# A change to a kernel

A Trainium2 kernel in raw Bass. Each change is traced through the code before it is run; then its result is given, and at the end why.

## The inputs

The reference program's inputs, by name, type and shape:

~~~text
x: float32 [8, 128, 128]
ctx_1024: float32 [8, 128, 128]
L0_attn_in_proj_w: float32 [512, 128]
L0_attn_conv_w: float32 [256, 1, 4]
L0_attn_conv_bias: float32 [256]
L0_attn_x_proj_w: float32 [40, 256]
L0_attn_dt_proj_w: float32 [256, 8]
L0_attn_dt_proj_bias: float32 [256]
L0_attn_A_log: float32 [256, 16]
L0_attn_D_skip: float32 [256]
L0_attn_convb_w: float32 [256, 1, 4]
L0_attn_convb_bias: float32 [256]
L0_attn_x_proj_b_w: float32 [40, 256]
L0_attn_dt_proj_b_w: float32 [256, 8]
L0_attn_dt_proj_b_bias: float32 [256]
L0_attn_A_b_log: float32 [256, 16]
L0_attn_D_b_skip: float32 [256]
L0_attn_out_proj_w: float32 [128, 256]
L0_xattn_Wq: float32 [128, 128]
L0_xattn_Wk: float32 [128, 128]
L0_xattn_Wv: float32 [128, 128]
L0_xattn_Wo: float32 [128, 128]
L0_ffn_gate_w: float32 [128, 8]
L0_ffn_w1: float32 [8, 128, 512]
L0_ffn_w2: float32 [8, 512, 128]
~~~

## The kernel

This version passes the check below. Parts that the changes do not touch are left out, as marked.

~~~python
from contextlib import ExitStack
import concourse.bass as bass
from concourse import mybir
F32 = mybir.dt.float32
BF16 = mybir.dt.bfloat16
U32 = mybir.dt.uint32
ALU = mybir.AluOpType
ACT = mybir.ActivationFunctionType
AX = mybir.AxisListType
P = 128
BANK = 512
EPS = 1e-5
def decoder_layer_kernel(nc, x, ctx_1024, in_proj_w, conv_w, conv_bias, x_proj_w, dt_proj_w, dt_proj_bias,
                         A_log, D_skip, convb_w, convb_bias, x_proj_b_w, dt_proj_b_w, dt_proj_b_bias,
                         A_b_log, D_b_skip, out_proj_w, Wq, Wk, Wv, Wo, gate_w, w1, w2, out):
    B, S, D = x.shape
    T = B * S
    TH = T // 2
    HB = B // 2
    DI = in_proj_w.shape[0] // 2
    NH = DI // P
    N = A_log.shape[1]
    R = dt_proj_w.shape[1]
    K = conv_w.shape[2]
    PAD = K - 1
    SP = S + 2 * PAD
    B3, C0, DT0 = 3 * N, 64, 96
    XM = DT0 + R
    VB = 6
    HEADS = 16
    DH = D // HEADS
    GH = 4
    CH = 8
    E = gate_w.shape[1]
    F = w1.shape[2]
    FC = F // P
    CAP = 160
    HC = CAP // 2
    SLOTS = E * CAP
    ST = SLOTS // P
    SCALE = float(DH) ** -0.5
    assert S == P and D == P and TH == BANK and NH == 2 and CH * S == 2 * BANK
    d_slots = nc.dram_tensor("dispatched_tokens", (SLOTS + T, D), F32).ap()
    d_expert = nc.dram_tensor("expert_outputs", (SLOTS + P, D), F32).ap()
    with ExitStack() as ctx:
        def sb(name, shape, dt=F32):
            return ctx.enter_context(nc.sbuf_tensor(name, shape, dt))
        def sem(name):
            return ctx.enter_context(nc.semaphore(name))
        bank = ctx.enter_context(nc.psum_tensor("bank", [P, 8, BANK], F32))
# ... lines 51 to 56 left out
        wqkvo = early[:, 512:1024].rearrange("p (n d) -> p n d", n=4)
        wout = early[:, 1024:1280]
        xproj = early[0:R + 2 * N, 1280:1792].rearrange("p (a d) -> p a d", a=2)
# ... lines 60 to 64 left out
        dtw = sb("dtw", [P, 2, NH, XM])
# ... lines 66 to 71 left out
        woutT = sb("woutT", [P, NH, D])
        xprojT = sb("xprojT", [P, 2, NH, XM])
        dtT = sb("dtT", [P, 2, NH, P])
        qkvoT = sb("qkvoT", [P, 4, D])
        diag_d = sb("diag_d", [P, 2, NH, P])
        sel = sb("sel", [B3, N, P], BF16)
        uT = sb("uT", [P, 2, NH, T])
# ... lines 79 to 86 left out
        delta = sb("delta", [P, 2, NH, T])
        du = uT
        arena = sb("arena", [P, 12, T])
        head_mask = sb("head_mask", [P, GH])
        k_maskT = sb("k_maskT", [P, B, GH, S])
        k_flat = k_maskT[:, :, :, :].rearrange("p b j k -> p (b j k)")
        v_ext = sb("v_ext", [P, B, HEADS, DH + 1])
        x1 = x_tok
        x2 = ctx_tok
        stats = sb("stats", [P, B, 6])
        moments = sb("moments", [P, B, 2])
        rstd = sb("rstd", [P, B])
        neg_half = sb("neg_half", [P, B])
        soft = [[(arena[:, 3 * h, :], arena[:, 3 * h + 1, :], arena[:, 3 * h + 2, :]) for h in range(NH)],
                [(k_flat[:, 2 * T * h:2 * T * h + T], k_flat[:, 2 * T * h + T:2 * T * h + 2 * T],
                  k_flat[:, 2 * T * h:2 * T * h + T]) for h in range(NH)]]
        rmax = sb("rmax", [P, 2, CH])
        rinv = sb("rinv", [P, HEADS])
        route = sb("route", [P, 3, B, E])
        route_b = sb("route_b", [P, 8, B])
        zeros = sb("zeros", [P, D])
# ... lines 108 to 117 left out
        ctxT = arena[:, 10, :]
        dA = [[arena[:, 2 * (g % 2) + h, :] for h in range(NH)] for g in range(2)]
        dBx = [[arena[:, 4 + 2 * (g % 2) + h, :] for h in range(NH)] for g in range(2)]
        hs = [[arena[:, 8 + 2 * (g % 2) + h, :] for h in range(NH)] for g in range(2)]
        rests = soft_t[0:2 * N, :]
        y_rest = arena[:, 0, 0:BANK]
        yzT = arena[:, 4:6, :]
        res1 = arena[:, 8, :].rearrange("p (b d) -> p b d", b=B)
        x1T = arena[:, 9, :]
        qT = arena[:, 10, :]
        prob = [arena[:, c, :].rearrange("p (h k) -> p h k", h=CH) for c in range(2)]
        probT = [arena[:, 2 + c, :].rearrange("p (h k) -> p h k", h=CH) for c in range(2)]
        attn = arena[:, 6, :].rearrange("p (b d) -> p b d", b=B)
        attnT = arena[:, 7, :].rearrange("p (b d) -> p b d", b=B)
        res2 = arena[:, 8, :].rearrange("p (b d) -> p b d", b=B)
        x2T = arena[:, 9, :]
        xe = arena[:, 0:2, :].rearrange("p a t -> p (a t)")[:, 0:SLOTS].rearrange("p (j d) -> p j d", j=ST)
# ... lines 135 to 142 left out
        def col(vec, h):
            return vec_cols[:, NH * vec + h:NH * vec + h + 1]
        x_in, win_in, small_in, wout_in = sem("x_in"), sem("win_in"), sem("small_in"), sem("wout_in")
        conv_w_in, small_gp_in = sem("conv_w_in"), sem("small_gp_in")
        ctx_in, attn_w_in, moe_w_in = sem("ctx_in"), sem("attn_w_in"), sem("moe_w_in")
# ... lines 148 to 150 left out
        ident_ok, consts_ok, dtw_ok, pads_ok = sem("ident_ok"), sem("consts_ok"), sem("dtw_ok"), sem("pads_ok")
# ... lines 152 to 157 left out
        dA_ok, dBx_ok, scanned = sem("dA_ok"), sem("dBx_ok"), sem("scanned")
        turned, acc_ok, part_ok, added = sem("turned"), sem("acc_ok"), sem("y_part_ok"), sem("added")
        var_ok, rstd_ok, x1_ok, x2_ok = sem("var_ok"), sem("rstd_ok"), sem("x1_ok"), sem("x2_ok")
        exp_ok = sem("exp_ok")
        gate_d, gate_exp, route_mask = sem("gate_shifted"), sem("gate_exp"), sem("route_mask")
        slots_ok, zero_ok, dispatched, xe_in = sem("slots_ok"), sem("zero_ok"), sem("dispatched"), sem("xe_in")
        eo_out, gathered, y_ok, stored = sem("eo_out"), sem("gathered"), sem("y_ok"), sem("stored")
        plan = [("xT0", 0), ("xT1", 1), ("winT", 2), ("wkT0", 3)]
        plan += [(f"xi{h}{th}", 2 * h + th) for h in range(NH) for th in range(2)]
        plan += [("u0_0", 4), ("u0_1", 5), ("xproj", 6), ("dtw", 7), ("wkT1", 0), ("woutT", 1), ("qkvo", 2)]
        plan += [("z00", 3), ("z01", 6), ("z10", 7), ("z11", 0), ("x0_0", 2), ("x0_1", 3), ("c0", 7)]
        plan += [(f"d0{h}{th}", 2 * h + th) for h in range(NH) for th in range(2)]
        plan += [("skip0_0", 7), ("skip0_1", 4), ("skip0_2", 5), ("y_rest", 6), ("u1_0", 0), ("u1_1", 1)]
# ... lines 171 to 175 left out
        plan += [("o0", 4), ("o1", 5), ("k0", 0), ("k1", 1), ("v0", 2), ("v1", 3)]
        plan += [("x1T0", 6), ("x1T1", 7), ("q0", 4), ("q1", 5)]
        plan += [("s0", 0, 2)]
        for i in range(1, 2 * B + 6):
            if i < 2 * B:
                plan += [(f"s{i}", 2 * (i % 2), 2)]
            if i <= 2 * B:
                plan += [(f"pT{i - 1}", 4, 2)]
            if i % 2 == 1 and 3 <= i < 2 * B + 3:
                plan += [(f"av{i // 2 - 1}", 6)]
            if i % 2 == 0 and 4 <= i < 2 * B + 4:
                plan += [(f"oT{i // 2 - 2}", 7)]
            if i % 2 == 1 and 5 <= i < 2 * B + 5:
                plan += [(f"wo{i // 2 - 2}", 7)]
        plan += [("x2T0", 4), ("x2T1", 5), ("logits", 6), ("count", 7), ("xeT0", 0), ("xeT1", 1), ("xeT2", 2)]
# ... lines 191 to 193 left out
        where, before, holder, uses = {}, {}, [None] * 8, [0] * 8
# ... lines 195 to 203 left out
        def wait_read(eng, name):
            i, n = where[name]
            eng.wait_ge(read[i], n + 1)
        def to_fill(pe, name):
            for old in before[name]:
                wait_read(pe, old)
            return bank[:, where[name][0], :]
        def filled(name, last):
            last.then_inc(full[where[name][0]], 1)
        def to_read(eng, name):
            i, n = where[name]
            eng.wait_ge(full[i], n + 1)
            return bank[:, i, :]
        def was_read(name, last):
            last.then_inc(read[where[name][0]], 1)
        SOFT_STEPS = ((9, 11), (10, 12), (13, 14), (14, 15))
        def half(th):
            return slice(TH * th, TH * th + TH)
        def group(g):
            return slice(HB * g, HB * g + HB)
        def tiles(ap, n):
            return ap.rearrange("p (a c) -> p a c", a=n)
# ... lines 226 to 263 left out
        def _(gp):
            steps = [0]
            def link(ins):
                steps[0] += 1
                ins.then_inc(pool, 1)
                gp.wait_ge(pool, steps[0])
# ... lines 270 to 278 left out
            gp.memset(xT[:, :, PAD + S:SP], 0.0).then_inc(pads_ok, 1)
            gp.memset(dtw[:, :, :, 0:DT0], 0.0).then_inc(dtw_ok, 1)
            gp.memset(xi[:, :, :, 0:PAD], 0.0).then_inc(pads_ok, 1)
            gp.memset(xi[:, :, :, PAD + S:SP], 0.0).then_inc(pads_ok, 1)
            gp.memset(xprojT[:, :, :, :], 0.0).then_inc(xpad_ok, 1)
            gp.memset(zeros[:, :], 0.0).then_inc(consts_ok, 1)
            gp.memset(v_ext[:, :, :, DH:DH + 1], 1.0).then_inc(consts_ok, 1)
            gp.memset(neg_half[:, :], -0.5).then_inc(consts_ok, 1)
            gp.memset(ones[:, :], 1.0).then_inc(consts_ok, 1)
            link(gp.memset(tri[:, :], 1.0))
            gp.affine_select(out=tri[:, :], in_=tri[:, :], compare_op=ALU.is_ge, fill=0.0, base=0,
                             pattern=[[1, P]], channel_multiplier=-1).then_inc(consts_ok, 1)
            gp.iota(rev_e[:, :, :], pattern=[[0, B], [-1, E]], base=E, channel_multiplier=0,
                    allow_small_or_imprecise_dtypes=True).then_inc(consts_ok, 1)
            gp.iota(dump[:, :], pattern=[[S, B]], base=SLOTS, channel_multiplier=1,
                    allow_small_or_imprecise_dtypes=True).then_inc(consts_ok, 1)
            def weigh_u(dr, h):
                gp.wait_ge(delta_ok, NH * dr + h + 1)
                for th in range(2):
                    wait_read(gp, f"u{dr}_{th}")
                gp.wait_ge(silu_ok, dr + 1)
                gp.wait_ge(u_used, dr + 1)
                gp.tensor_tensor(du[:, dr, h, :], delta[:, dr, h, :], uT[:, dr, h, :], ALU.mult).then_inc(du_ok, 1)
            def dbx_step(g, slot, dr, restarts=False):
                gp.wait_ge(b_sb, g + 1)
                for h in range(NH):
                    if not isinstance(g, int) or g >= 2:
                        gp.wait_ge(scanned, NH * (g - 2) + h + 1)
                    if restarts:
                        edge = (S - 1) * dr
                        link(gp.memset(tiles(dA[slot][h], B)[:, :, edge:edge + 1], 0.0))
                    gp.tensor_tensor(dBx[slot][h], du[:, dr, h, :], b_row[:, slot, :], ALU.mult).then_inc(dBx_ok, 1)
            for h in range(NH):
                weigh_u(0, h)
# ... lines 313 to 320 left out
            with gp.Fori(1, N // 2, 1) as i:
                for j in range(2):
                    dbx_step(N + 2 * i + j, j, 1)
            def rstds(norm):
                for g in range(2):
                    gp.wait_ge(var_ok, B * norm + HB * g + HB)
                    link(gp.tensor_scalar(rstd[:, group(g)], moments[:, group(g), 1], EPS, None, ALU.add))
                    gp.tensor_tensor(rstd[:, group(g)], rstd[:, group(g)], neg_half[:, group(g)],
                                     ALU.pow).then_inc(rstd_ok, 1)
            rstds(0)
            rstds(1)
            gp.wait_ge(zero_ok, 32)
            gp.wait_ge(slots_ok, 1)
            for b in range(B):
                gp.indirect_dma_start(d_slots, bass.IndirectOffsetOnAxis(slot_u[:, b:b + 1], 0),
                                      x2[:, b, :], None).then_inc(dispatched, 16)
            gp.wait_ge(slots_ok, 2)
            gp.wait_ge(eo_out, 16 * (E // 2))
# ... lines 339 to 343 left out
        def _(sc):
            def evacuate(name, dst, rearranged=lambda ap: ap, func=ACT.Copy, **how):
                was_read(name, sc.activation(dst, rearranged(to_read(sc, name)), func, **how))
            evacuate("xT1", xT[:, group(1), PAD:PAD + S], lambda ap: tiles(ap, HB))
# ... lines 348 to 354 left out
            def silu_u(dr):
                for th in range(2):
                    evacuate(f"u{dr}_{th}", uT[:, dr, 0, half(th)], func=ACT.Silu, bias=col(dr, 0))
                sc.wait_ge(conv_ok, dr + 1)
                sc.activation(uT[:, dr, 1, :], u_pre[:, dr, :], ACT.Silu, bias=col(dr, 1)).then_inc(silu_ok, 1)
            wait_read(sc, "xproj")
            silu_u(0)
            evacuate("qkvo", qkvoT[:, :, :], lambda ap: tiles(ap, 4))
            for h in range(NH):
                for th in range(2):
                    evacuate(f"z{h}{th}", szT[:, h, half(th)], func=ACT.Silu)
            def copy_rows(dr, th):
                sc.activation(rows[C0:XM, half(th)], to_read(sc, f"x{dr}_{th}")[C0:XM, :],
                              ACT.Copy).then_inc(dt_rows_ok, 1)
            def copy_c(dr):
                evacuate(f"c{dr}", c_col[:, dr, :, :], lambda ap: tiles(ap[:, 0:B * N], B))
            def abs_relu(dr, h, th):
                e, relu, _ = soft[dr][h]
                name = f"d{dr}{h}{th}"
                sc.activation(e[:, half(th)], to_read(sc, name), ACT.Abs, bias=col(2 + dr, h)).then_inc(act, 1)
                evacuate(name, relu[:, half(th)], func=ACT.Relu, bias=col(2 + dr, h))
            def exp_abs(dr, h):
                e = soft[dr][h][0]
                sc.wait_ge(act, 2 * NH * dr + 2 * h + 2)
                sc.activation(e, e, ACT.Exp, scale=-1.0).then_inc(soft_in, 1)
            def log_one_plus(dr, h):
                e, _, ln = soft[dr][h]
                sc.wait_ge(soft_in, 2 * NH * dr + NH)
                if dr:
                    sc.wait_ge(e_used, NH * dr + h + 1)
                sc.activation(ln, e, ACT.Ln, bias=1.0).then_inc(soft_in, 1)
# ... lines 386 to 398 left out
            def y_parts(g, n, slot, dr):
                sc.wait_ge(turned, 4 * g + 4)
                if not isinstance(g, int) or g >= 2:
                    sc.wait_ge(added, g - 1)
                for b in range(VB, B):
                    at = DI * (b - VB)
                    last = sc.activation(y_part[:, slot, at:at + DI], bank[:, 5, at:at + DI], ACT.Copy,
                                         scale=c_col[:, dr, b, bass.ds(n, 1)])
                last.then_inc(part_ok, 1)
            def scan_step(g, n, slot, dr):
                sc.wait_ge(b_bc, g + 1)
                if not isinstance(g, int) or g >= 2:
                    sc.wait_ge(dBx_ok, NH * (g - 1))
                sc.activation(b_row[:, slot, :], bank[:, 0:2, :].rearrange("p a t -> p (a t)"),
                              ACT.Copy).then_inc(b_sb, 1)
                inner = slice(1 - dr, S - dr)
                for h in range(NH):
                    if not isinstance(g, int) or g >= 2:
                        sc.wait_ge(scanned, NH * (g - 2) + h + 1)
                    sc.activation(tiles(dA[slot][h], B)[:, :, inner], tiles(delta[:, dr, h, :], B)[:, :, inner],
                                  ACT.Exp, scale=a_neg[:, dr, h, bass.ds(n, 1)]).then_inc(dA_ok, 1)
# ... lines 420 to 454 left out
                    last = sc.activation(k_maskT[:, group(g), j, :], src, ACT.Copy, scale=head_mask[:, j:j + 1])
                was_read(f"k{g}", last)
            for g in range(2):
                evacuate(f"v{g}", v_ext[:, group(g), :, 0:DH].rearrange("p b h e -> p (b h) e"),
                         lambda ap: tiles(ap, HB * HEADS))
            evacuate("x1T1", x1T[:, half(1)])
            for g in range(2):
                evacuate(f"q{g}", qT[:, half(g)])
            for i in range(2 * B + 1):
                if i < 2 * B:
                    wait_read(sc, f"s{i}")
                    sc.activation(prob[i % 2], prob[i % 2], ACT.Exp, scale=SCALE).then_inc(exp_ok, 1)
                if i >= 1:
                    c = i - 1
                    to_read(sc, f"pT{c}")
                    was_read(f"pT{c}", sc.activation(probT[c % 2].rearrange("p h k -> p (h k)"),
                                                     bank[:, 4:6, :].rearrange("p a t -> p (a t)"), ACT.Copy))
            evacuate("x2T1", x2T[:, half(1)])
            sc.wait_ge(gate_d, 1)
            sc.activation(route[:, 1, :, :], route[:, 0, :, :], ACT.Exp).then_inc(gate_exp, 1)
            evacuate("xeT0", xeT[:, 0:BANK])
            evacuate("xeT2", xeT[:, 2 * BANK:SLOTS], lambda ap: ap[:, 0:SLOTS - 2 * BANK])
# ... lines 477 to 484 left out
        def _(pe):
            def turn(dst, src):
                return pe.transpose(dst, src, ident[0:src.shape[0], 0:src.shape[0]])
            def turn_group(name, sources):
                dst = to_fill(pe, name)
                for n, src in enumerate(sources):
                    last = turn(dst[0:src.shape[1], src.shape[0] * n:src.shape[0] * (n + 1)], src)
                filled(name, last)
# ... lines 493 to 504 left out
            def project_in(name, c, th):
                dst = to_fill(pe, name)
                filled(name, pe.matmul(dst, winT[:, c, :], xT[:, group(th), PAD:PAD + S], start=True, stop=True))
# ... lines 508 to 510 left out
            def conv(dr):
                wait_read(pe, f"wkT{dr}")
                for th in range(2):
                    dst = to_fill(pe, f"u{dr}_{th}")
                    for k in range(K):
                        off = k if dr == 0 else 2 * PAD - k
                        last = pe.matmul(dst, wkT[:, dr, k, :], xT[:, group(th), off:off + S],
                                         start=(k == 0), stop=(k == K - 1))
                    filled(f"u{dr}_{th}", last)
# ... lines 520 to 522 left out
            RX = R + 2 * N
# ... lines 524 to 531 left out
            pe.wait_ge(wout_in, 16)
            turn_group("woutT", [wout[:, P * h:P * h + P] for h in range(NH)])
            pe.wait_ge(attn_w_in, 64)
            turn_group("qkvo", [wqkvo[:, n, :] for n in range(4)])
            for h in range(NH):
                for th in range(2):
                    project_in(f"z{h}{th}", NH + h, th)
            def project_rows(dr, th):
                wait_read(pe, f"u{dr}_{th}")
                pe.wait_ge(silu_ok, dr + 1)
                dst = to_fill(pe, f"x{dr}_{th}")
                for h in range(NH):
                    last = pe.matmul(dst[0:XM, :], xprojT[:, dr, h, :], uT[:, dr, h, half(th)],
                                     start=(h == 0), stop=(h == NH - 1))
                filled(f"x{dr}_{th}", last)
            def turn_c(dr):
                pe.wait_ge(dt_rows_ok, 2 * dr + 2)
                dst = to_fill(pe, f"c{dr}")
                for b in range(B):
                    last = pe.transpose(dst[:, N * b:N * b + N], rows[C0:C0 + N, S * b:S * b + S],
                                        ident[C0:C0 + N, C0:C0 + N])
                filled(f"c{dr}", last)
            def project_delta(dr, h, th):
                pe.wait_ge(dt_rows_ok, 2 * dr + th + 1)
                dst = to_fill(pe, f"d{dr}{h}{th}")
                filled(f"d{dr}{h}{th}", pe.matmul(dst, dtT[DT0:XM, dr, h, :], rows[DT0:XM, half(th)],
                                                  start=True, stop=True))
# ... lines 559 to 584 left out
            def to_all(dr, n, done):
                for th in range(2):
                    last = pe.matmul(bank[:, th, :], sel[:, bass.ds(n, 1), :].rearrange("p a m -> p (a m)"),
                                     parts[:, dr, half(th)], start=True, stop=True)
                last.then_inc(done, 1)
            def add_part(g, slot):
                pe.wait_ge(part_ok, g + 1)
                return pe.matmul(bank[:, 6, :], ident[:, :], y_part[:, slot, :], start=False, stop=False,
                                 skip_group_check=True)
# ... lines 594 to 653 left out
            for g in range(2):
                turn_group(f"ctxT{g}", [ctx_tok[:, b, :] for b in range(HB * g, HB * g + HB)])
            wait_read(pe, "woutT")
            for g in range(2):
                for h in range(NH):
# ... lines 659 to 666 left out
            for g in range(2):
                wait_read(pe, f"ctxT{g}")
                dst = to_fill(pe, f"k{g}")
                filled(f"k{g}", pe.matmul(dst, qkvoT[:, 1, :], ctxT[:, half(g)], start=True, stop=True))
            for g in range(2):
                dst = to_fill(pe, f"v{g}")
                for b in range(HB):
                    t0 = TH * g + S * b
                    last = pe.matmul(dst[:, D * b:D * b + D], ctxT[:, t0:t0 + S], qkvoT[:, 2, :],
                                     start=True, stop=True)
                filled(f"v{g}", last)
            for g in range(2):
                pe.wait_ge(x1_ok, HB * (g + 1))
                turn_group(f"x1T{g}", [x1[:, b, :] for b in range(HB * g, HB * g + HB)])
            for g in range(2):
                wait_read(pe, f"x1T{g}")
                dst = to_fill(pe, f"q{g}")
                filled(f"q{g}", pe.matmul(dst, qkvoT[:, 0, :], x1T[:, half(g)], start=True, stop=True))
            def scores(i):
                b, c = i // 2, i % 2
                to_fill(pe, f"s{i}")
                for g in (2 * c, 2 * c + 1):
                    rows = slice(32 * g, 32 * g + 32)
                    last = pe.matmul(bank[:, g, :], qT[rows, S * b:S * b + S],
                                     k_maskT[rows, b, :, :].rearrange("p j k -> p (j k)"), start=True, stop=True)
                filled(f"s{i}", last)
            def turn_probs(i):
                pe.wait_ge(exp_ok, i + 1)
                to_fill(pe, f"pT{i}")
                for h in range(CH):
                    last = turn(bank[:, 4 + h // 4, S * (h % 4):S * (h % 4) + S], prob[i % 2][:, h, :])
                filled(f"pT{i}", last)
            def weigh_values(i):
                b, c = i // 2, i % 2
                wait_read(pe, f"pT{i}")
                dst = to_fill(pe, f"av{b}")
                for h in range(CH * c, CH * c + CH):
                    last = pe.matmul(dst[:, (DH + 1) * h:(DH + 1) * (h + 1)], probT[c][:, h % CH, :],
                                     v_ext[:, b, h, :], start=True, stop=True)
                if c:
                    filled(f"av{b}", last)
            for g in range(2):
                wait_read(pe, f"q{g}")
                wait_read(pe, f"k{g}")
                wait_read(pe, f"v{g}")
            pe.wait_ge(consts_ok, 7)
            scores(0)
            for i in range(1, 2 * B + 6):
                if i < 2 * B:
                    scores(i)
                if i <= 2 * B:
                    turn_probs(i - 1)
                if 2 <= i <= 2 * B + 1:
                    weigh_values(i - 2)
                if i % 2 == 0 and 4 <= i < 2 * B + 4:
                    b = i // 2 - 2
                    wait_read(pe, f"av{b}")
                    turn_group(f"oT{b}", [attn[:, b, :]])
                if i % 2 == 1 and 5 <= i < 2 * B + 5:
                    b = i // 2 - 2
                    dst = to_fill(pe, f"wo{b}")
                    filled(f"wo{b}", pe.matmul(dst[:, 0:D], attnT[:, b, :], qkvoT[:, 3, :], start=True, stop=True))
            for g in range(2):
                pe.wait_ge(x2_ok, HB * (g + 1))
                turn_group(f"x2T{g}", [x2[:, b, :] for b in range(HB * g, HB * g + HB)])
            pe.wait_ge(moe_w_in, 48)
            dst = to_fill(pe, "logits")
            for b in range(B):
                wait_read(pe, f"x2T{b // HB}")
                last = pe.matmul(dst[:, E * b:E * b + E], x2T[:, S * b:S * b + S], gate[:, :], start=True, stop=True)
            filled("logits", last)
            pe.wait_ge(route_mask, 1)
            dst = to_fill(pe, "count")
            masks = route_mask_bf[:, :, :].rearrange("p b e -> p (b e)")
            pe.matmul(dst[:, 0:B * E], tri[:, :], masks, start=True, stop=False, skip_group_check=True)
# ... lines 742 to 768 left out
        def _(ve):
            steps = [0]
            def link(ins):
                steps[0] += 1
                ins.then_inc(dve, 1)
                ve.wait_ge(dve, steps[0])
            def evacuate(name, dst, rearranged=lambda ap: ap):
                was_read(name, ve.tensor_copy(dst, rearranged(to_read(ve, name))))
# ... lines 777 to 784 left out
            def conv(dr):
                pre = tiles(u_pre[:, dr, :], B)
                for k in range(K):
                    off = k if dr == 0 else 2 * PAD - k
                    src, tap = xi[:, 1, :, off:off + S], cw[:, dr, 1, k:k + 1]
                    if k == 0:
                        link(ve.tensor_scalar(pre, src, tap, None, ALU.mult))
                    else:
                        last = ve.scalar_tensor_tensor(pre, src, tap, pre, ALU.mult, ALU.add)
                        if k < K - 1:
                            link(last)
                last.then_inc(conv_ok, 1)
# ... lines 797 to 808 left out
            was_read("xproj", ve.tensor_copy(vec_cols[:, :], src[:, 256:256 + 6 * NH]))
            evacuate("wkT1", wkT[:, 1, :, :], lambda ap: tiles(ap, K))
            evacuate("woutT", woutT[:, :, :], lambda ap: tiles(ap[:, 0:NH * P], NH))
# ... lines 812 to 837 left out
            def log1p_rest(dr, h):
                e, relu, _ = soft[dr][h]
                ve.wait_ge(soft_in, 2 * NH * dr + h + 1)
                link(ve.tensor_scalar(soft_t[:, :], e, 1.0, -1.0, ALU.add, ALU.add))
                link(ve.tensor_tensor(soft_t[:, :], e, soft_t[:, :], ALU.subtract))
                ve.tensor_tensor(relu, relu, soft_t[:, :], ALU.add).then_inc(e_used, 1)
                ve.wait_ge(e_used, NH * dr + h + 1)
            def finish_delta(dr, h):
                _, relu, ln = soft[dr][h]
                ve.wait_ge(soft_in, 2 * NH * dr + NH + h + 1)
                ve.tensor_tensor(delta[:, dr, h, :], relu, ln, ALU.add).then_inc(delta_ok, 1)
# ... lines 849 to 858 left out
            def scan_step(g, slot, dr):
                for h in range(NH):
                    ve.wait_ge(dA_ok, NH * g + h + 1)
                    ve.wait_ge(dBx_ok, NH * g + h + 1)
                    if not isinstance(g, int) or g >= 2:
                        ve.wait_ge(turned, 4 * (g - 1))
                    o, a, v = hs[slot][h], dA[slot][h], dBx[slot][h]
                    if dr:
                        o, a, v = o[:, ::-1], a[:, ::-1], v[:, ::-1]
                    ve.tensor_tensor_scan(o, a, v, 0.0, ALU.mult, ALU.add).then_inc(scanned, 1)
            def sum_y(g, n, dr):
                for b in range(VB):
                    ve.wait_ge(turned, 4 * g + b // 2 + 1)
                    if isinstance(g, int) and g == 0:
                        wait_read(ve, f"skip0_{b // 2}")
                    else:
                        ve.wait_ge(acc_ok, VB * (g - 1) + b + 1)
                    at = DI * (b % 2)
                    ve.scalar_tensor_tensor(acc[:, b, :], bank[:, 2 + b // 2, at:at + DI],
                                            c_col[:, dr, b, bass.ds(n, 1)], acc[:, b, :],
                                            ALU.mult, ALU.add).then_inc(acc_ok, 1)
# ... lines 880 to 910 left out
            def moments_of(res, b):
                link(ve.bn_stats(stats[:, b, :], res[:, b, :]))
                ve.bn_aggr(moments[:, b, :], stats[:, b, :]).then_inc(var_ok, 1)
            def normalize(res, dst, norm, g, done):
                ve.wait_ge(rstd_ok, 2 * norm + g + 1)
                for b in range(HB * g, HB * g + HB):
                    ve.tensor_scalar(dst[:, b, :], res[:, b, :], moments[:, b, 0:1], rstd[:, b:b + 1],
                                     ALU.subtract, ALU.mult).then_inc(done, 1)
            for g in range(2):
                src = tiles(to_read(ve, f"o{g}"), HB)
# ... lines 921 to 927 left out
            def shift_scores(i):
                c = i % 2
                to_read(ve, f"s{i}")
                src = bank[:, 2 * c:2 * c + 2, :].rearrange("p a (j k) -> p (a j) k", j=GH)
                if i >= 2:
                    to_read(ve, f"pT{i - 2}")
                    wait_read(ve, f"s{i - 2}")
                link(ve.tensor_reduce(rmax[:, c, :], src, AX.X, ALU.max))
                was_read(f"s{i}", ve.tensor_tensor(prob[c], src, rmax[:, c, :].unsqueeze(2).to_broadcast([P, CH, S]),
                                                   ALU.subtract))
            def normalize_heads(b):
                o = to_read(ve, f"av{b}")[:, 0:HEADS * (DH + 1)].rearrange("p (h e) -> p h e", h=HEADS)
                link(ve.reciprocal(rinv[:, :].unsqueeze(2), o[:, :, DH:DH + 1]))
                was_read(f"av{b}", ve.tensor_tensor(
                    attn[:, b, :].rearrange("p (h e) -> p h e", h=HEADS), o[:, :, 0:DH],
                    rinv[:, :].unsqueeze(2).to_broadcast([P, HEADS, DH]), ALU.mult))
            for i in range(2 * B + 6):
                if i < 2 * B:
                    shift_scores(i)
                if i % 2 == 1 and 3 <= i < 2 * B + 3:
                    normalize_heads(i // 2 - 1)
                if i % 2 == 0 and 4 <= i < 2 * B + 4:
                    b = i // 2 - 2
                    evacuate(f"oT{b}", attnT[:, b, :], lambda ap: ap[:, 0:P])
                if i % 2 == 1 and 5 <= i < 2 * B + 5:
                    b = i // 2 - 2
                    src = to_read(ve, f"wo{b}")
                    was_read(f"wo{b}", ve.tensor_tensor(res2[:, b, :], src[:, 0:D], x1[:, b, :], ALU.add))
                    wait_read(ve, f"wo{b}")
                    moments_of(res2, b)
                if i == 2 * HB + 5:
                    normalize(res2, x2, 1, 0, x2_ok)
            normalize(res2, x2, 1, 1, x2_ok)
            evacuate("x2T0", x2T[:, half(0)])
            top, chosen, total, prob_top, place, fits, slot, take = (route_b[:, k, :] for k in range(8))
            def over_e(ap):
                return ap.unsqueeze(2).to_broadcast([P, B, E])
            logits = to_read(ve, "logits")[:, 0:B * E].rearrange("p (b e) -> p b e", b=B)
# ... lines 966 to 1000 left out
_INS = ["x", "ctx_1024", "L0_attn_in_proj_w", "L0_attn_conv_w", "L0_attn_conv_bias", "L0_attn_x_proj_w",
# ... lines 1002 to 1005 left out
def kernel(**inputs):
# ... lines 1007 to 1012 left out
    for name in _INS:
        a = _np.ascontiguousarray(inputs[name])
        arrays[f"in_{name}"] = a
        args.append(nc.dram_tensor(f"in_{name}", a.shape, _mybir.dt.from_np(a.dtype), kind="ExternalInput").ap())
    shape = inputs["x"].shape
    args.append(nc.dram_tensor("out_0", shape, _mybir.dt.from_np(_np.dtype("float32")), kind="ExternalOutput").ap())
# ... lines 1019 to 1022 left out
~~~

## The check

Each version is built for the chip and then run in the instruction-level simulator with its race detector on. The run must end, and the outputs must be finite and agree with the reference within bounds. A version can fail by a data race, a semaphore race, a deadlock, NaN or inf, wrong values, a read of memory that it has not written, or a refusal by the build. The simulator fills memory that was never written with NaN and refuses most reads of bytes that still belong to an earlier tile.

## Change 1, to the kernel above

~~~diff
--- before.py
+++ after.py
@@ -31,6 +31,7 @@
     DH = D // HEADS
     GH = 4
     CH = 8
+    LAST = 2 * B + 6
     E = gate_w.shape[1]
     F = w1.shape[2]
     FC = F // P
@@ -72,7 +73,8 @@
         woutT = sb("woutT", [P, NH, D])
         xprojT = sb("xprojT", [P, 2, NH, XM])
         dtT = sb("dtT", [P, 2, NH, P])
-        qkvoT = sb("qkvoT", [P, 4, D])
+        qkvT = sb("qkvT", [P, 3, D])
+        woT = sb("woT", [P, HEADS // GH, D])
         diag_d = sb("diag_d", [P, 2, NH, P])
         sel = sb("sel", [B3, N, P], BF16)
         uT = sb("uT", [P, 2, NH, T])
@@ -90,7 +92,7 @@
         head_mask = sb("head_mask", [P, GH])
         k_maskT = sb("k_maskT", [P, B, GH, S])
         k_flat = k_maskT[:, :, :, :].rearrange("p b j k -> p (b j k)")
-        v_ext = sb("v_ext", [P, B, HEADS, DH + 1])
+        v_pad = delta[:, :, :, :].rearrange("p a h t -> p (a h t)").rearrange("p (b h e) -> p b h e", b=B, h=HEADS)
         x1 = x_tok
         x2 = ctx_tok
         stats = sb("stats", [P, B, 6])
@@ -101,7 +103,7 @@
                 [(k_flat[:, 2 * T * h:2 * T * h + T], k_flat[:, 2 * T * h + T:2 * T * h + 2 * T],
                   k_flat[:, 2 * T * h:2 * T * h + T]) for h in range(NH)]]
         rmax = sb("rmax", [P, 2, CH])
-        rinv = sb("rinv", [P, HEADS])
+        rsum = sb("rsum", [P, 2, CH])
         route = sb("route", [P, 3, B, E])
         route_b = sb("route_b", [P, 8, B])
         zeros = sb("zeros", [P, D])
@@ -119,16 +121,16 @@
         dA = [[arena[:, 2 * (g % 2) + h, :] for h in range(NH)] for g in range(2)]
         dBx = [[arena[:, 4 + 2 * (g % 2) + h, :] for h in range(NH)] for g in range(2)]
         hs = [[arena[:, 8 + 2 * (g % 2) + h, :] for h in range(NH)] for g in range(2)]
+        wo_pad = arena[:, 11, 0:BANK].rearrange("p (h e) -> p h e", h=HEADS)
         rests = soft_t[0:2 * N, :]
         y_rest = arena[:, 0, 0:BANK]
-        yzT = arena[:, 4:6, :]
+        yzT = uT[:, 0, :, :]
         res1 = arena[:, 8, :].rearrange("p (b d) -> p b d", b=B)
         x1T = arena[:, 9, :]
         qT = arena[:, 10, :]
-        prob = [arena[:, c, :].rearrange("p (h k) -> p h k", h=CH) for c in range(2)]
-        probT = [arena[:, 2 + c, :].rearrange("p (h k) -> p h k", h=CH) for c in range(2)]
-        attn = arena[:, 6, :].rearrange("p (b d) -> p b d", b=B)
-        attnT = arena[:, 7, :].rearrange("p (b d) -> p b d", b=B)
+        prob = [arena[:, c, :].rearrange("p (h k) -> p h k", h=CH) for c in range(3)]
+        probT = [arena[:, 3 + c, :].rearrange("p (h k) -> p h k", h=CH) for c in range(2)]
+        outT = [arena[:, 6, BANK * c:BANK * c + BANK] for c in range(2)]
         res2 = arena[:, 8, :].rearrange("p (b d) -> p b d", b=B)
         x2T = arena[:, 9, :]
         xe = arena[:, 0:2, :].rearrange("p a t -> p (a t)")[:, 0:SLOTS].rearrange("p (j d) -> p j d", j=ST)
@@ -158,13 +160,15 @@
         dA_ok, dBx_ok, scanned = sem("dA_ok"), sem("dBx_ok"), sem("scanned")
         turned, acc_ok, part_ok, added = sem("turned"), sem("acc_ok"), sem("y_part_ok"), sem("added")
         var_ok, rstd_ok, x1_ok, x2_ok = sem("var_ok"), sem("rstd_ok"), sem("x1_ok"), sem("x2_ok")
-        exp_ok = sem("exp_ok")
+        exp_ok, sums_ok, prob_ok = sem("exp_ok"), sem("sums_ok"), sem("prob_ok")
+        av_half = sem("av_half")
+        wo_pad_ok, v_zero = sem("wo_pad_ok"), sem("v_zero")
         gate_d, gate_exp, route_mask = sem("gate_shifted"), sem("gate_exp"), sem("route_mask")
         slots_ok, zero_ok, dispatched, xe_in = sem("slots_ok"), sem("zero_ok"), sem("dispatched"), sem("xe_in")
         eo_out, gathered, y_ok, stored = sem("eo_out"), sem("gathered"), sem("y_ok"), sem("stored")
         plan = [("xT0", 0), ("xT1", 1), ("winT", 2), ("wkT0", 3)]
         plan += [(f"xi{h}{th}", 2 * h + th) for h in range(NH) for th in range(2)]
-        plan += [("u0_0", 4), ("u0_1", 5), ("xproj", 6), ("dtw", 7), ("wkT1", 0), ("woutT", 1), ("qkvo", 2)]
+        plan += [("u0_0", 4), ("u0_1", 5), ("xproj", 6), ("dtw", 7), ("wkT1", 0), ("woutT", 1), ("qkv", 2), ("woT", 4)]
         plan += [("z00", 3), ("z01", 6), ("z10", 7), ("z11", 0), ("x0_0", 2), ("x0_1", 3), ("c0", 7)]
         plan += [(f"d0{h}{th}", 2 * h + th) for h in range(NH) for th in range(2)]
         plan += [("skip0_0", 7), ("skip0_1", 4), ("skip0_2", 5), ("y_rest", 6), ("u1_0", 0), ("u1_1", 1)]
@@ -176,15 +180,13 @@
         plan += [("o0", 4), ("o1", 5), ("k0", 0), ("k1", 1), ("v0", 2), ("v1", 3)]
         plan += [("x1T0", 6), ("x1T1", 7), ("q0", 4), ("q1", 5)]
         plan += [("s0", 0, 2)]
-        for i in range(1, 2 * B + 6):
-            if i < 2 * B:
-                plan += [(f"s{i}", 2 * (i % 2), 2)]
-            if i <= 2 * B:
-                plan += [(f"pT{i - 1}", 4, 2)]
-            if i % 2 == 1 and 3 <= i < 2 * B + 3:
-                plan += [(f"av{i // 2 - 1}", 6)]
+        for i in range(LAST):
+            if i + 1 < 2 * B:
+                plan += [(f"s{i + 1}", 2 * ((i + 1) % 2), 2)]
+            if 2 <= i < 2 * B + 2:
+                plan += [(f"pT{i - 2}", 4, 2)]
             if i % 2 == 0 and 4 <= i < 2 * B + 4:
-                plan += [(f"oT{i // 2 - 2}", 7)]
+                plan += [(f"av{i // 2 - 2}", 6)]
             if i % 2 == 1 and 5 <= i < 2 * B + 5:
                 plan += [(f"wo{i // 2 - 2}", 7)]
         plan += [("x2T0", 4), ("x2T1", 5), ("logits", 6), ("count", 7), ("xeT0", 0), ("xeT1", 1), ("xeT2", 2)]
@@ -281,8 +283,10 @@
             gp.memset(xi[:, :, :, 0:PAD], 0.0).then_inc(pads_ok, 1)
             gp.memset(xi[:, :, :, PAD + S:SP], 0.0).then_inc(pads_ok, 1)
             gp.memset(xprojT[:, :, :, :], 0.0).then_inc(xpad_ok, 1)
+            link(gp.memset(wo_pad, 0.0))
+            gp.wait_ge(attn_w_in, 64)
+            gp.tensor_copy(wo_pad[:, :, 0:DH], wqkvo[:, 3, :].rearrange("p (h e) -> p h e", h=HEADS)).then_inc(wo_pad_ok, 1)
             gp.memset(zeros[:, :], 0.0).then_inc(consts_ok, 1)
-            gp.memset(v_ext[:, :, :, DH:DH + 1], 1.0).then_inc(consts_ok, 1)
             gp.memset(neg_half[:, :], -0.5).then_inc(consts_ok, 1)
             gp.memset(ones[:, :], 1.0).then_inc(consts_ok, 1)
             link(gp.memset(tri[:, :], 1.0))
@@ -321,14 +325,24 @@
             with gp.Fori(1, N // 2, 1) as i:
                 for j in range(2):
                     dbx_step(N + 2 * i + j, j, 1)
+            def rstd_of(norm, g):
+                gp.wait_ge(var_ok, B * norm + HB * g + HB)
+                link(gp.tensor_scalar(rstd[:, group(g)], moments[:, group(g), 1], EPS, None, ALU.add))
+                gp.tensor_tensor(rstd[:, group(g)], rstd[:, group(g)], neg_half[:, group(g)],
+                                 ALU.pow).then_inc(rstd_ok, 1)
             def rstds(norm):
                 for g in range(2):
-                    gp.wait_ge(var_ok, B * norm + HB * g + HB)
-                    link(gp.tensor_scalar(rstd[:, group(g)], moments[:, group(g), 1], EPS, None, ALU.add))
-                    gp.tensor_tensor(rstd[:, group(g)], rstd[:, group(g)], neg_half[:, group(g)],
-                                     ALU.pow).then_inc(rstd_ok, 1)
+                    rstd_of(norm, g)
+            gp.wait_ge(dA_ok, NH * 2 * N)
+            gp.memset(v_pad[:, :, :, DH:32], 0.0).then_inc(v_zero, 1)
             rstds(0)
-            rstds(1)
+            for i in range(2 * B):
+                if i == 2 * HB + 6:
+                    rstd_of(1, 0)
+                gp.wait_ge(sums_ok, i + 1)
+                gp.tensor_tensor(prob[i % 3], prob[i % 3], rsum[:, i % 2, :].unsqueeze(2).to_broadcast([P, CH, S]),
+                                 ALU.mult).then_inc(prob_ok, 1)
+            rstd_of(1, 1)
             gp.wait_ge(zero_ok, 32)
             gp.wait_ge(slots_ok, 1)
             for b in range(B):
@@ -359,7 +373,8 @@
                 sc.activation(uT[:, dr, 1, :], u_pre[:, dr, :], ACT.Silu, bias=col(dr, 1)).then_inc(silu_ok, 1)
             wait_read(sc, "xproj")
             silu_u(0)
-            evacuate("qkvo", qkvoT[:, :, :], lambda ap: tiles(ap, 4))
+            evacuate("qkv", qkvT[:, :, :], lambda ap: tiles(ap[:, 0:3 * D], 3))
+            evacuate("woT", woT[:, :, :], lambda ap: tiles(ap, HEADS // GH))
             for h in range(NH):
                 for th in range(2):
                     evacuate(f"z{h}{th}", szT[:, h, half(th)], func=ACT.Silu)
@@ -455,20 +470,30 @@
                     last = sc.activation(k_maskT[:, group(g), j, :], src, ACT.Copy, scale=head_mask[:, j:j + 1])
                 was_read(f"k{g}", last)
             for g in range(2):
-                evacuate(f"v{g}", v_ext[:, group(g), :, 0:DH].rearrange("p b h e -> p (b h) e"),
+                evacuate(f"v{g}", v_pad[:, group(g), :, 0:DH].rearrange("p b h e -> p (b h) e"),
                          lambda ap: tiles(ap, HB * HEADS))
             evacuate("x1T1", x1T[:, half(1)])
             for g in range(2):
                 evacuate(f"q{g}", qT[:, half(g)])
-            for i in range(2 * B + 1):
+            for i in range(LAST):
                 if i < 2 * B:
                     wait_read(sc, f"s{i}")
-                    sc.activation(prob[i % 2], prob[i % 2], ACT.Exp, scale=SCALE).then_inc(exp_ok, 1)
-                if i >= 1:
-                    c = i - 1
+                    sc.activation(prob[i % 3], prob[i % 3], ACT.Exp, scale=SCALE).then_inc(exp_ok, 1)
+                if 2 <= i < 2 * B + 2:
+                    c = i - 2
                     to_read(sc, f"pT{c}")
+                    if c >= 2:
+                        if c % 2:
+                            to_read(sc, f"av{c // 2 - 1}")
+                        else:
+                            sc.wait_ge(av_half, c // 2)
                     was_read(f"pT{c}", sc.activation(probT[c % 2].rearrange("p h k -> p (h k)"),
                                                      bank[:, 4:6, :].rearrange("p a t -> p (a t)"), ACT.Copy))
+                if i % 2 == 0 and 4 <= i < 2 * B + 4:
+                    b = i // 2 - 2
+                    if b >= 2:
+                        to_read(sc, f"wo{b - 2}")
+                    evacuate(f"av{b}", outT[b % 2])
             evacuate("x2T1", x2T[:, half(1)])
             sc.wait_ge(gate_d, 1)
             sc.activation(route[:, 1, :, :], route[:, 0, :, :], ACT.Exp).then_inc(gate_exp, 1)
@@ -532,7 +557,9 @@
             pe.wait_ge(wout_in, 16)
             turn_group("woutT", [wout[:, P * h:P * h + P] for h in range(NH)])
             pe.wait_ge(attn_w_in, 64)
-            turn_group("qkvo", [wqkvo[:, n, :] for n in range(4)])
+            turn_group("qkv", [wqkvo[:, n, :] for n in range(3)])
+            pe.wait_ge(wo_pad_ok, 1)
+            turn_group("woT", [wo_pad[:, GH * g:GH * g + GH, :].rearrange("p h e -> p (h e)") for g in range(HEADS // GH)])
             for h in range(NH):
                 for th in range(2):
                     project_in(f"z{h}{th}", NH + h, th)
@@ -667,12 +694,12 @@
             for g in range(2):
                 wait_read(pe, f"ctxT{g}")
                 dst = to_fill(pe, f"k{g}")
-                filled(f"k{g}", pe.matmul(dst, qkvoT[:, 1, :], ctxT[:, half(g)], start=True, stop=True))
+                filled(f"k{g}", pe.matmul(dst, qkvT[:, 1, :], ctxT[:, half(g)], start=True, stop=True))
             for g in range(2):
                 dst = to_fill(pe, f"v{g}")
                 for b in range(HB):
                     t0 = TH * g + S * b
-                    last = pe.matmul(dst[:, D * b:D * b + D], ctxT[:, t0:t0 + S], qkvoT[:, 2, :],
+                    last = pe.matmul(dst[:, D * b:D * b + D], ctxT[:, t0:t0 + S], qkvT[:, 2, :],
                                      start=True, stop=True)
                 filled(f"v{g}", last)
             for g in range(2):
@@ -681,7 +708,7 @@
             for g in range(2):
                 wait_read(pe, f"x1T{g}")
                 dst = to_fill(pe, f"q{g}")
-                filled(f"q{g}", pe.matmul(dst, qkvoT[:, 0, :], x1T[:, half(g)], start=True, stop=True))
+                filled(f"q{g}", pe.matmul(dst, qkvT[:, 0, :], x1T[:, half(g)], start=True, stop=True))
             def scores(i):
                 b, c = i // 2, i % 2
                 to_fill(pe, f"s{i}")
@@ -691,41 +718,44 @@
                                      k_maskT[rows, b, :, :].rearrange("p j k -> p (j k)"), start=True, stop=True)
                 filled(f"s{i}", last)
             def turn_probs(i):
-                pe.wait_ge(exp_ok, i + 1)
+                pe.wait_ge(prob_ok, i + 1)
                 to_fill(pe, f"pT{i}")
                 for h in range(CH):
-                    last = turn(bank[:, 4 + h // 4, S * (h % 4):S * (h % 4) + S], prob[i % 2][:, h, :])
+                    last = turn(bank[:, 4 + h // 4, S * (h % 4):S * (h % 4) + S], prob[i % 3][:, h, :])
                 filled(f"pT{i}", last)
             def weigh_values(i):
                 b, c = i // 2, i % 2
                 wait_read(pe, f"pT{i}")
-                dst = to_fill(pe, f"av{b}")
+                dst = bank[:, where[f"av{b}"][0], :] if c else to_fill(pe, f"av{b}")
                 for h in range(CH * c, CH * c + CH):
-                    last = pe.matmul(dst[:, (DH + 1) * h:(DH + 1) * (h + 1)], probT[c][:, h % CH, :],
-                                     v_ext[:, b, h, :], start=True, stop=True)
-                if c:
+                    g, j = h // GH, h % GH
+                    last = pe.matmul(dst[32 * j:32 * j + 32, S * g:S * g + S], v_pad[:, b, h, :],
+                                     probT[c][:, h % CH, :], start=True, stop=True)
+                if not c:
+                    last.then_inc(av_half, 1)
+                else:
                     filled(f"av{b}", last)
             for g in range(2):
                 wait_read(pe, f"q{g}")
                 wait_read(pe, f"k{g}")
                 wait_read(pe, f"v{g}")
-            pe.wait_ge(consts_ok, 7)
+            pe.wait_ge(v_zero, 1)
             scores(0)
-            for i in range(1, 2 * B + 6):
-                if i < 2 * B:
-                    scores(i)
-                if i <= 2 * B:
-                    turn_probs(i - 1)
-                if 2 <= i <= 2 * B + 1:
-                    weigh_values(i - 2)
-                if i % 2 == 0 and 4 <= i < 2 * B + 4:
+            for i in range(LAST):
+                if i + 1 < 2 * B:
+                    scores(i + 1)
+                if 2 <= i < 2 * B + 2:
+                    turn_probs(i - 2)
+                if 3 <= i < 2 * B + 3:
+                    weigh_values(i - 3)
+                if i % 2 == 1 and 5 <= i < 2 * B + 5:
                     b = i // 2 - 2
                     wait_read(pe, f"av{b}")
-                    turn_group(f"oT{b}", [attn[:, b, :]])
-                if i % 2 == 1 and 5 <= i < 2 * B + 5:
-                    b = i // 2 - 2
                     dst = to_fill(pe, f"wo{b}")
-                    filled(f"wo{b}", pe.matmul(dst[:, 0:D], attnT[:, b, :], qkvoT[:, 3, :], start=True, stop=True))
+                    for g in range(HEADS // GH):
+                        last = pe.matmul(dst[:, 0:D], outT[b % 2][:, S * g:S * g + S], woT[:, g, :],
+                                         start=(g == 0), stop=(g == HEADS // GH - 1))
+                    filled(f"wo{b}", last)
             for g in range(2):
                 pe.wait_ge(x2_ok, HB * (g + 1))
                 turn_group(f"x2T{g}", [x2[:, b, :] for b in range(HB * g, HB * g + HB)])
@@ -735,6 +765,7 @@
                 wait_read(pe, f"x2T{b // HB}")
                 last = pe.matmul(dst[:, E * b:E * b + E], x2T[:, S * b:S * b + S], gate[:, :], start=True, stop=True)
             filled("logits", last)
+            pe.wait_ge(consts_ok, 6)
             pe.wait_ge(route_mask, 1)
             dst = to_fill(pe, "count")
             masks = route_mask_bf[:, :, :].rearrange("p b e -> p (b e)")
@@ -929,33 +960,31 @@
                 c = i % 2
                 to_read(ve, f"s{i}")
                 src = bank[:, 2 * c:2 * c + 2, :].rearrange("p a (j k) -> p (a j) k", j=GH)
+                if i >= 3:
+                    to_read(ve, f"pT{i - 3}")
                 if i >= 2:
-                    to_read(ve, f"pT{i - 2}")
                     wait_read(ve, f"s{i - 2}")
                 link(ve.tensor_reduce(rmax[:, c, :], src, AX.X, ALU.max))
-                was_read(f"s{i}", ve.tensor_tensor(prob[c], src, rmax[:, c, :].unsqueeze(2).to_broadcast([P, CH, S]),
+                was_read(f"s{i}", ve.tensor_tensor(prob[i % 3], src, rmax[:, c, :].unsqueeze(2).to_broadcast([P, CH, S]),
                                                    ALU.subtract))
-            def normalize_heads(b):
-                o = to_read(ve, f"av{b}")[:, 0:HEADS * (DH + 1)].rearrange("p (h e) -> p h e", h=HEADS)
-                link(ve.reciprocal(rinv[:, :].unsqueeze(2), o[:, :, DH:DH + 1]))
-                was_read(f"av{b}", ve.tensor_tensor(
-                    attn[:, b, :].rearrange("p (h e) -> p h e", h=HEADS), o[:, :, 0:DH],
-                    rinv[:, :].unsqueeze(2).to_broadcast([P, HEADS, DH]), ALU.mult))
-            for i in range(2 * B + 6):
+            def sum_exps(i):
+                ve.wait_ge(exp_ok, i + 1)
+                if i >= 2:
+                    ve.wait_ge(prob_ok, i - 1)
+                link(ve.tensor_reduce(rsum[:, i % 2, :], prob[i % 3], AX.X, ALU.add))
+                ve.reciprocal(rsum[:, i % 2, :], rsum[:, i % 2, :]).then_inc(sums_ok, 1)
+            for i in range(LAST + 1):
                 if i < 2 * B:
                     shift_scores(i)
-                if i % 2 == 1 and 3 <= i < 2 * B + 3:
-                    normalize_heads(i // 2 - 1)
-                if i % 2 == 0 and 4 <= i < 2 * B + 4:
-                    b = i // 2 - 2
-                    evacuate(f"oT{b}", attnT[:, b, :], lambda ap: ap[:, 0:P])
-                if i % 2 == 1 and 5 <= i < 2 * B + 5:
-                    b = i // 2 - 2
+                if 1 <= i <= 2 * B:
+                    sum_exps(i - 1)
+                if i % 2 == 0 and 6 <= i < 2 * B + 6:
+                    b = i // 2 - 3
                     src = to_read(ve, f"wo{b}")
                     was_read(f"wo{b}", ve.tensor_tensor(res2[:, b, :], src[:, 0:D], x1[:, b, :], ALU.add))
                     wait_read(ve, f"wo{b}")
                     moments_of(res2, b)
-                if i == 2 * HB + 5:
+                if i == 2 * HB + 6:
                     normalize(res2, x2, 1, 0, x2_ok)
             normalize(res2, x2, 1, 1, x2_ok)
             evacuate("x2T0", x2T[:, half(0)])
~~~

### Trace

1. Hunks in order.
 - `LAST = 2 * B + 6`. T = 2·512 = 1024 and S = 128 give B = 8, HB = 4, DH = 8, so LAST = 22.
 - `qkvoT` splits into `qkvT` [P,3,128] and `woT` [P,4,128].
 - `v_ext` becomes `v_pad`, a view of `delta`. `rinv` becomes `rsum` [P,2,8].
 - `wo_pad` is arena 11, columns 0:512. `yzT` moves to `uT[:, 0]`. `prob` takes arena 0,1,2, `probT` arena 3,4, `outT` the halves of arena 6.
 - New semaphores: `sums_ok`, `prob_ok`, `av_half`, `wo_pad_ok`, `v_zero`.
 - Plan: "qkv" on bank 2, "woT" on bank 4, no "oT", attention names re-timed.
 - GpSimd builds `wo_pad`, zeroes the `v_pad` tail, multiplies `prob` by `rsum`, and splits `rstds`.
 - ScalarE, TensorE and VectorE attention loops are re-timed; the `consts_ok` wait goes from 7 to 6 and moves.

2. Space. `qkvoT` was 2048 bytes; `qkvT` plus `woT` is 1536 + 2048. `v_ext` frees 8·16·9·4 = 4608 bytes. Usage shrinks.

3. Shape of `v_pad`. `delta` has 2·2·1024 = 4096 elements per partition, and 8·16·e = 4096 gives e = 32. `v_pad[:, b, h, :]` is a [128,32] stationary operand; `DH:32` leaves 24 columns to zero.

4. Does anything still read `delta` when `v_pad` is written? `delta` is read by `weigh_u` on GpSimd and by Exp on ScalarE. The memset follows `gp.wait_ge(dA_ok, NH * 2 * N)`; each of the 2N steps gives NH increments, so that value means every Exp is done. `weigh_u` is earlier on the same engine, each core touches only its own partitions, and later `dbx_step` trips wait on `scanned`, which depends on dBx made from that `du`. The ScalarE write of `0:DH` comes after waits on `dBx_ok` and, in `y_parts`, on `turned`, whose transposes follow the scans that waited `dA_ok` for its own Exps. TensorE waits `v_zero` and reads of `v0`, `v1` before `scores(0)`. The memset and the evacuation touch disjoint columns.

5. `wo_pad`. The memset is linked, `attn_w_in` 64 is awaited, and 8 of each 32 columns are copied. TensorE waits `wo_pad_ok` before `turn_group("woT", ...)`. The next printed user of arena 11 is `hs[1][1]`: that scan waits `dA_ok`, issued by ScalarE after `evacuate("woT", ...)`, so the transpose has finished reading. `early` is used before `arena` is created, so it cannot be a view of it. Lines 108 to 117, where further views may be defined, are left out; an early view on arena 11 cannot be excluded.

6. Bank 4 for woT. The holder is `u0_0`, read in `silu_u(0)`. ScalarE order is u0, qkv, woT, z; TensorE fills qkv, woT, z. No circular wait is present. The `qkv` evacuation takes 384 columns as 3 tiles.

7. Attention values. With h = 4g+j, `dst[32*j:32*j+32, S*g:S*g+S]` receives v_padᵀ·probT: rows 32j+e, with query on the free axis. Transposing `wo_pad[:, 4g:4g+4, :]` gives woT[32j+e, g, out] = Wo[out, 8h+e]. Accumulating over g = 0..3 gives attn·Woᵀ; padding rows are zero on both sides. Normalizing before the transpose uses query partitions, as `rsum` does.

8. Is `start=True` in shared bank 6 harmful? Per the Trainium skill's PSUM page, the first-matmul flag clears bits, not data, over the bank and the quadrants written. Each av block is one matmul and nothing adds later, so earlier columns survive. The 32-partition output starts at 0/32/64/96 select column tiles of one full-K row tile; the TensorE page allows that placement.

9. `prob` ring of 3. Trip i = 3 writes prob[0] after `to_read(ve, "pT0")`, so the transpose has read it. Exp waits `s{i}`; `sum_exps(i)` waits `exp_ok` i+1; GpSimd waits `sums_ok` i+1; TensorE waits `prob_ok` i+1. `rsum[m%2]` is rewritten only after `prob_ok` ≥ m−1, meaning multiply m−2 is complete. The reduce is linked before `reciprocal`. `rmax` keeps `wait_read(ve, s{i-2})`.

10. `probT` ring of 2. At c = 2 ScalarE waits `av_half` 1, set by `weigh_values(0)`. At c = 3 it waits full av0, set by `weigh_values(1)`. At c = 14 it needs av_half 7, from b = 6; at c = 15, av6. Each matches the last reader of the overwritten slot.

11. `outT` and banks 6, 7. outT[b%2] with b ≥ 2 waits full wo{b−2}. av{b} starts on TensorE trip 2b+3 through `to_fill`, waiting for av{b−1}, read on ScalarE trip 2b+2. The c = 1 half uses no `to_fill`, which is right because the same use continues. wo{b} goes on TensorE trip 2b+5, read on VectorE trip 2b+6. The plan lists av at 2b+4 rather than 2b+3, but only av uses bank 6 there, so the order per bank holds.

12. Deadlock in a middle trip, i = 8? VectorE 8 needs s8 and pT5 from TensorE 7. pT5 needs multiply 5, hence `sum_exps(5)` on VectorE 6 and Exp 5 on ScalarE 5. ScalarE 8 needs pT6 (TensorE 8; sum on VectorE 7; Exp 6 on ScalarE 6), then `weigh_values(4)` of TensorE 7, then av2, filled by `weigh_values(5)` on TensorE 8. TensorE 8's scores(9) needs s7 read on VectorE 7. All edges point backwards.

13. Ends of the loops. At i = 0, s1 is planned and issued after s0. The last pT15 is at i = 17, weigh 15 at 18, av7 read at 18, wo7 at 19, residual 7 at VectorE 20; every range covers it.

14. rstd inside the multiply loop. GpSimd reaches `rstd_of(1, 0)` at i = 14 after sums_ok 14, given by `sum_exps(13)` early in VectorE trip 14. var_ok 12 arrives with b = 3 on VectorE 12. `normalize` sits at the end of trip 14, so rstd_ok 3 can arrive. `rstd_of(1, 1)` waits var_ok 16 after all multiplies.

15. `consts_ok` count. Increments are now zeros, neg_half, ones, tri, rev_e, dump = 6; the count matmul waits 6 after its `route_mask` companion is also required. Would a left-out wait still ask for 7? Unseen. VectorE is already behind GpSimd through `rstd_ok`, so it has no need of one.

16. `yzT` on `uT[:, 0]`: same [P,2,T] shape. The printed readers of direction 0 are `weigh_u`, forward dBx and projection, all before the reverse scans finish. The writers lie in left-out lines.

17. Arena 2 and 4 as `prob[2]`, `probT[1]`: former dA and dBx slots, last read by scans that precede LayerNorm 1, which precedes q and scores. The multiply on GpSimd touches SBUF only.

18. Weighing. No printed line gives a fault. The riskiest new access is the reuse of `delta` as `v_pad`, closed by `gp.wait_ge(dA_ok, NH * 2 * N)` together with `pe.wait_ge(v_zero, 1)`. What remains is hidden: a view on arena 11 or a stale `consts_ok` threshold. The forecast is a pass.

Verdict before the run: it passes the check (chance of passing: 77 in 100).

### Result

The version passed the check.

## Why change 1 passed

A near version deadlocked:

~~~text
DeadlockException: Deadlock detected!
simulate(): machine quiescent with 36 timeline(s) still parked — deadlock:
  core 0 I-1987: parked on SemWait { wait: SyncWait { sync_type: semaphore, id: 121, ant_name: Some("bank4_read"), wait_mode: sem_ge_imm, wait_value: Some(10), wait_reg: None }, receive_overhead_ns: 29 }
  core 0 I-316: parked on SemWait { wait: SyncWait { sync_type: semaphore, id: 162, ant_name: Some("sums_ok"), wait_mode: sem_ge_imm, wait_value: Some(8), wait_reg: None }, receive_overhead_ns: 35 }
[cut]
~~~

From that version to this one:

~~~diff
--- before.py
+++ after.py
@@ -162,5 +162,5 @@
         var_ok, rstd_ok, x1_ok, x2_ok = sem("var_ok"), sem("rstd_ok"), sem("x1_ok"), sem("x2_ok")
         exp_ok, sums_ok, prob_ok = sem("exp_ok"), sem("sums_ok"), sem("prob_ok")
-        av_done = sem("av_done")
+        av_half = sem("av_half")
         wo_pad_ok, v_zero = sem("wo_pad_ok"), sem("v_zero")
         gate_d, gate_exp, route_mask = sem("gate_shifted"), sem("gate_exp"), sem("route_mask")
@@ -484,5 +484,8 @@
                     to_read(sc, f"pT{c}")
                     if c >= 2:
-                        sc.wait_ge(av_done, c - 1)
+                        if c % 2:
+                            to_read(sc, f"av{c // 2 - 1}")
+                        else:
+                            sc.wait_ge(av_half, c // 2)
                     was_read(f"pT{c}", sc.activation(probT[c % 2].rearrange("p h k -> p (h k)"),
                                                      bank[:, 4:6, :].rearrange("p a t -> p (a t)"), ACT.Copy))
@@ -729,7 +732,7 @@
                     last = pe.matmul(dst[32 * j:32 * j + 32, S * g:S * g + S], v_pad[:, b, h, :],
                                      probT[c][:, h % CH, :], start=True, stop=True)
-                    if h == CH - 1:
-                        last.then_inc(av_done, 1)
-                if c:
+                if not c:
+                    last.then_inc(av_half, 1)
+                else:
                     filled(f"av{b}", last)
             for g in range(2):
~~~

The easiest place to break was the reuse of the two `probT` slots. The rule comes from the code: a wait may ask only for matmuls that do not themselves need the read which the wait holds back. For even c, `sc.wait_ge(av_half, c // 2)` needs the batch's first half, `weigh_values(c - 2)`. For odd c, `to_read(sc, f"av{c // 2 - 1}")` needs the second half, also `weigh_values(c - 2)`.

The near version incremented under `if h == CH - 1`. With c = 1, h runs 8 to 15 and never equals 7, so `av_done` rose once per batch, not once per half. ScalarE waited for c - 1: 1 and 2 arrive from `weigh_values(0)` and `(2)`, but at c = 4 the value 3 needs `weigh_values(4)`, which itself waits for pT4 to be read.

ScalarE then stops in trip 6 after Exp 6. `sums_ok` stays at 7, which matches the `sums_ok` wait for 8. TensorE's `turn_probs(5)` needs pT4 read, which is likely the `bank4_read` wait for 10: u0_0, woT, skip0_1, o0, q0 and pT0 to pT4 make ten if the left-out plan lines add none. The printed part of the message does not show the `av_done` wait itself.

On a chip. No chip run of this version is shown, and a pass in the simulator leaves that open.

The trace in hindsight. The forecast was right. Step 10 decided it: it matched each `probT` reuse to its last reader, and step 12 traced the cycle's edges.

Step 12's "All edges point backwards" is false. pT6 and `weigh_values(5)` are issued in TensorE trip 8 and awaited in ScalarE trip 8. They are same-trip edges, yet acyclic, since from ScalarE both groups need only work of trip 7 or earlier, such as the pT5 read and Exp 6.

Step 15's "waits 6 after its `route_mask` companion" is false: `pe.wait_ge(consts_ok, 6)` comes before `pe.wait_ge(route_mask, 1)`.

Steps 5, 15 and 16 rested partly on left-out lines. The pass settles their doubts for the simulator: an early view on arena 11, a stale `consts_ok` threshold, and the writers of `yzT`.

To carry over. When a ring-slot wait counts increments placed inside a loop over absolute indices, count how often the condition fires for each half, and check that the awaited increment does not depend on the read being held back.
